# A change to a kernel

A Trainium2 kernel in Tile. Each change is traced through the code before it is run; then its result is given, and at the end why.

## The inputs

From the reference program:

~~~python
kernel_name = 'mk_xattn_seq_d1_seqx_r2_d3dc25'
_drawn_inputs = setup_inputs
def setup_inputs(seed: int=0):
    np.random.seed(seed)
    _w = jnp.asarray
    def _rec_inputs():
        import jax
        import jax.numpy as jnp
        _rk = jax.random.key(seed)
        x = -0.0003929 + 0.9999 * jax.random.normal(jax.random.fold_in(_rk, 1), (8, 512, 1024), jnp.float32)
        _lenS = 512 - jax.random.randint(jax.random.fold_in(_rk, 7), (8,), 0, max(1, 512 // 4) + 1, jnp.int32)
        _lenS2 = 512 - jax.random.randint(jax.random.fold_in(_rk, 8), (8,), 0, max(1, 512 // 4) + 1, jnp.int32)
        _ctx_2048P = jax.random.normal(jax.random.fold_in(_rk, 11), (8, 16, 1024), jnp.float32)
        _ctx_2048c = jax.random.dirichlet(jax.random.fold_in(_rk, 511), 0.3 * jnp.ones((16,), jnp.float32), (8, 512))
        _ctx_2048t = jnp.einsum('bsk,bkd->bsd', _ctx_2048c, _ctx_2048P)
        _ctx_2048t = _ctx_2048t * jax.lax.rsqrt(jnp.mean(jnp.square(_ctx_2048t)) + 1e-12) * 0.953939
        ctx_2048 = 2.81802e-05 + 1.00001 * (_ctx_2048t + 0.3 * jax.random.normal(jax.random.fold_in(_rk, 611), (8, 512, 1024), jnp.float32))
        return (x, ctx_2048)
    x, ctx_2048 = _rec_inputs()
    def _L0_xattn_setup():
        import jax, jax.numpy as jnp
        import numpy as np
        B, C1, C2, N = (8, 512, 512, 1024)
        D = C2 // 8
        key = jax.random.key(seed)
        ks = jax.random.split(key, 8)
        s1 = 1.0 / np.sqrt(C1)
        s2 = 1.0 / np.sqrt(C2)
        return {'x1': jax.random.normal(ks[0], (B, C1, N), jnp.float32), 'x2': jax.random.normal(ks[1], (B, C2, N), jnp.float32), 'Wq': jax.random.uniform(ks[2], (D, C1), jnp.float32, -s1, s1), 'bq': jax.random.uniform(ks[3], (D,), jnp.float32, -s1, s1), 'Wk': jax.random.uniform(ks[4], (D, C2), jnp.float32, -s2, s2), 'bk': jax.random.uniform(ks[5], (D,), jnp.float32, -s2, s2), 'Wv': jax.random.uniform(ks[6], (C1, C2), jnp.float32, -s2, s2), 'bv': jax.random.uniform(ks[7], (C1,), jnp.float32, -s2, s2)}
    _L0_xattn_all = _L0_xattn_setup()
    _L0_xattn_in = {k: v for k, v in _L0_xattn_all.items() if k in ('Wq', 'bq', 'Wk', 'bk', 'Wv', 'bv')}
    del _L0_xattn_all
    return {'x': x, 'ctx_2048': ctx_2048, 'L0_xattn_Wq': _L0_xattn_in['Wq'], 'L0_xattn_bq': _L0_xattn_in['bq'], 'L0_xattn_Wk': _L0_xattn_in['Wk'], 'L0_xattn_bk': _L0_xattn_in['bk'], 'L0_xattn_Wv': _L0_xattn_in['Wv'], 'L0_xattn_bv': _L0_xattn_in['bv']}
def setup_inputs(seed=0):
    import zlib
    import numpy as np
    out = dict(_drawn_inputs(seed))
    spreads = {}
    factors = {'L0_xattn_bq': 2.746, 'L0_xattn_bk': 8.0}
    for name, (base, spread) in spreads.items():
        noise = np.random.default_rng([zlib.crc32(name.encode()), seed]).standard_normal(out[name].shape)
        drawn = base * np.exp(spread * noise) if base else spread * noise
        out[name] = jnp.asarray(drawn.astype(out[name].dtype))
    for name, factor in factors.items():
        out[name] = (out[name] * factor).astype(out[name].dtype)
    return out
~~~

## The kernel

This version passes the check below. Parts that the changes do not touch are left out, as marked.

~~~python
from contextlib import ExitStack
import concourse.bass as bass
import concourse.tile as tile
from concourse import mybir
from concourse.bass import ts
from concourse.bass_isa import ReduceOp
from concourse._compat import with_exitstack
F32 = mybir.dt.float32
AF = mybir.ActivationFunctionType
ALU = mybir.AluOpType
@with_exitstack
def kernel_body(
    ctx: ExitStack,
    tc: tile.TileContext,
    x1: bass.AP,
    x2: bass.AP,
    x2T: bass.AP,
    wqk: bass.AP,
    bqk: bass.AP,
    wvT: bass.AP,
    bv: bass.AP,
    out: bass.AP,
):
    nc = tc.nc
    P = 128
    B, C, N = x1.shape
    D = wqk.shape[3]
    CT = C // P
    H = 512
    MH = N // P // 2
    WARM = 12
    lo, hi = slice(0, D), slice(D, 2 * D)
    const = ctx.enter_context(tc.tile_pool(name="const", bufs=1))
    sb = ctx.enter_context(tc.tile_pool(name="sb", bufs=1))
    dram = ctx.enter_context(
        tc.tile_pool(name="dram", bufs=2, space=bass.MemoryType.DRAM)
    )
    ps_s = ctx.enter_context(
        tc.tile_pool(name="ps_s", bufs=4, space=bass.MemoryType.PSUM)
    )
    ps_a = ctx.enter_context(
        tc.tile_pool(name="ps_a", bufs=1, space=bass.MemoryType.PSUM)
    )
    wqk_sb = const.tile([P, 2, CT, D], F32, name="wqk_sb")
    bqk_sb = const.tile([P, 2], F32, name="bqk_sb")
    wq_sb, wk_sb = wqk_sb[:, 0], wqk_sb[:, 1]
    bq_sb, bk_sb = bqk_sb[:, 0:1], bqk_sb[:, 1:2]
    bv_sb = const.tile([P, CT], F32, name="bv_sb")
    w = {
        k: const.tile([P, 2, C // 2], F32, name=f"w_{k}")
        for k in ("11", "12", "21", "22", "S1", "S2", "S4")
    }
    def load_values():
        for r in range(2):
            for k in range(2):
                nc.sync.dma_start(w[f"{r + 1}{k + 1}"], wvT[r, k])
    def left_sums(a, *ks):
        for k in ks:
            if k == "S3":
                nc.vector.tensor_tensor(a["21"], a["11"], a["21"], ALU.subtract)
                a["S3"] = a["21"]
            elif k == "S4":
                nc.vector.tensor_tensor(a[k], a["12"], a["S2"], ALU.subtract)
            else:
                x, y = {"S1": ("21", "22"), "S2": ("11", "S1")}[k]
                nc.vector.tensor_tensor(a[k], a[x], a[y], ALU.subtract)
    def value_sums(*ks):
        for k in ks:
            out, x, y, op = {
                "S1": ("S1", "21", "22", ALU.add),
                "S2": ("S2", "S1", "11", ALU.subtract),
                "S3": ("21", "11", "21", ALU.subtract),
                "S4": ("S4", "12", "S2", ALU.subtract),
            }[k]
            nc.vector.tensor_tensor(w[out], w[x], w[y], op)
        w["S3"] = w["21"]
    class Batch:
        def __init__(self, b):
            self.b = b
            self.a, self.e, self.t, self.y, self.o = {}, {}, {}, {}, {}
            self.mx, self.top, self.den, self.few, self.rden, self.row = {}, {}, {}, {}, {}, {}
            self.tmp, self.bank = {}, {}
            self.inner = {}
            self.six = 2 <= b < B - 2
            self.one = b >= 1
    def load_x(s, x):
        s.x = sb.tile([P, CT, N], F32, tag="x", name=f"x_{s.b}_{x.tensor.name}")
        for c in range(CT):
            nc.sync.dma_start(s.x[:, c, :], x[s.b, ts(c, P), :])
    def load_a(s, *ks):
        for k in ks:
            s.a[k] = sb.tile(
                [P, MH, C // 2], F32, tag=f"a{k}", name=f"a{k}_{s.b}", bufs=1 + (k[0] == "2")
            )
            nc.sync.dma_start(s.a[k], x2T[s.b, int(k[0]) - 1, int(k[1]) - 1])
    def sum_a(s, *ks):
        for k in ks:
            if k != "S3":
                s.a[k] = sb.tile([P, MH, C // 2], F32, tag=f"a{k}", name=f"a{k}_{s.b}")
        left_sums(s.a, *ks)
    def copied_s4(s):
        s.a["S4"] = sb.tile([P, MH, C // 2], F32, tag="aS4", name=f"aS4_{s.b}")
        nc.scalar.mul(s.a["S4"], s.a["S2"], -1.0)
    def add_s4(s):
        nc.gpsimd.dma_start(s.a["S4"], x2T[s.b, 0, 1], accum_op=ALU.add)
    def begin_s1(s):
        s.a["S1"] = sb.tile([P, MH, C // 2], F32, tag="aS1", name=f"aS1_{s.b}")
        nc.scalar.mul(s.a["S1"], s.a["22"], -1.0)
    def end_s1(s):
        nc.gpsimd.dma_start(s.a["S1"], x2T[s.b, 1, 0], accum_op=ALU.add)
    def negate(s, k):
        if k == "S2":
            s.a[k] = sb.tile([P, MH, C // 2], F32, tag="aS2", name=f"aS2_{s.b}")
        else:
            s.a[k] = s.a["21"]
        nc.scalar.mul(s.a[k], s.a["S1" if k == "S2" else "21"], -1.0)
    def add_11(s, k):
        nc.gpsimd.dma_start(s.a[k], x2T[s.b, 0, 0], accum_op=ALU.add)
    def project(s, nm, w_sb, bank=None):
        if bank:
            ps = ps_a.tile([P, H], F32, tag=bank, name=f"ps_{nm}_{s.b}")
        else:
            ps = ps_s.tile([P, H], F32, tag="s", name=f"ps_{nm}_{s.b}")
        for c in range(CT):
            for h, r in ((0, lo), (1, hi)):
                nc.tensor.matmul(
                    ps[r, :],
                    w_sb[:, c, :],
                    s.x[:, c, ts(h, H)],
                    start=(c == 0),
                    stop=(c == CT - 1),
                )
        return ps
    def queries(s, bank=None):
        ps = project(s, "q", wq_sb, bank)
        s.q = sb.tile([P, N], F32, tag="q", name=f"q_{s.b}", bufs=2)
        def evict():
            halves = ((0, lo, hi), (1, hi, lo))
            for h, r, o in halves:
                nc.scalar.activation(
                    s.q[r, ts(h, H)], ps[r, :], AF.Identity, bias=bq_sb[r, :]
                )
            for h, r, o in halves:
                nc.sync.dma_start(s.q[o, ts(h, H)], s.q[r, ts(h, H)])
        return evict
    def keys(s, bank=None):
        ps = project(s, "k", wk_sb, bank)
        s.k = sb.tile([P, H], F32, tag="k", name=f"k_{s.b}")
        nc.scalar.activation(s.k, ps, AF.Identity, bias=bk_sb)
    def scores(s, h, i, bank=None, parts=(slice(0, 512),)):
        if i == 0:
            s.e[h] = sb.tile([P, 2, MH, H], F32, tag=f"e{h}", name=f"e_{s.b}_{h}")
        e = s.e[h]
        name = f"{s.b}_{h}_{i}"
        ps = [
            ps_a.tile([P, H], F32, tag=f"{bank}{g}", name=f"ps_s{bank}{g}_{name}")
            if bank else ps_s.tile([P, H], F32, tag="s", name=f"ps_s{g}_{name}")
            for g in range(2)
        ]
        def score(n):
            for g, r in ((0, lo), (1, hi)):
                nc.tensor.matmul(
                    ps[g][:, n], s.k[r, ts(i, P)], s.q[r, ts(h, H)][:, n], start=True, stop=True
                )
        for n in parts:
            score(n)
        def copy(*halves):
            for g in halves or range(2):
                nc.scalar.copy(e[:, g, i, :], ps[g])
        copy.ps, copy.score = ps, score
        return copy
    def fold(s, h, i, kind, op):
        e = s.e[h]
        if i == 1:
            s.mx[h] = sb.tile([P, 2, H], F32, tag="fold", name=f"{kind}_{s.b}_{h}", bufs=2)
        f = s.mx[h]
        nc.vector.tensor_tensor(f, e[:, :, 0, :] if i == 1 else f, e[:, :, i, :], op)
    def folds(s, h, kind, op, to=MH):
        for i in range(1, to):
            fold(s, h, i, kind, op)
            yield
    def fold_halves(s, h, op):
        f = s.mx[h]
        nc.vector.tensor_tensor(f[:, 0, :], f[:, 0, :], f[:, 1, :], op)
    def highest(s, h, halves=True):
        if halves:
            fold_halves(s, h, ALU.max)
        s.top[h] = sb.tile([P, H], F32, tag="top", name=f"top_{s.b}_{h}", bufs=2)
        nc.gpsimd.partition_all_reduce(s.top[h], s.mx[h][:, 0, :], P, ReduceOp.max)
    def total(s, h):
        fold_halves(s, h, ALU.add)
        reduce_total(s, h)
    def sum_1(s):
        t = s.t["T3"]
        s.mx[1] = sb.tile([P, 2, H], F32, tag="fold", name=f"sum_{s.b}_1", bufs=2)
        nc.vector.tensor_tensor(s.mx[1], t[:, 0:2, :], t[:, 2:4, :], ALU.add)
        fold_halves(s, 1, ALU.add)
    def total_1(s):
        sum_1(s)
        reduce_total(s, 1)
    def reduce_total(s, h):
        s.den[h] = sb.tile([P, H], F32, tag="den", name=f"den_{s.b}_{h}", bufs=2)
        nc.gpsimd.partition_all_reduce(s.den[h], s.mx[h][:, 0, :], P, ReduceOp.add)
        s.few[h] = sb.tile([P, H // P], F32, tag="few", name=f"few_{s.b}_{h}", bufs=2)
        nc.gpsimd.dma_start(
            s.few[h], s.den[h][0:1, :].rearrange("o (p f) -> o p f", p=P)
        )
    def invert(s, h):
        nc.vector.reciprocal(s.few[h], s.few[h])
        s.row[h] = row = dram.tile([1, H], F32, tag="row", name=f"row_{s.b}_{h}")
        nc.gpsimd.dma_start(row.rearrange("o (p f) -> (o p) f", p=P), s.few[h])
    def spread(s, h):
        s.rden[h] = s.den[h]
        nc.gpsimd.dma_start(s.rden[h], s.row[h].broadcast_to([P, H]))
    def shares(s, h):
        invert(s, h)
        spread(s, h)
    def first_exponentials(s, g, i):
        e = s.e[0][:, g, i, :]
        nc.vector.tensor_tensor(e, e, s.top[0], ALU.subtract)
        nc.scalar.activation(e, e, AF.Exp)
    def lower(s, h, i):
        e = s.e[h][:, :, i, :]
        top = s.top[h].unsqueeze(1).to_broadcast([P, 2, H])
        nc.vector.tensor_tensor(e, e, top, ALU.subtract)
    def lowers(s, h, of, to):
        for i in range(of, to):
            lower(s, h, i)
            yield
    def exponential(s, h, i):
        e = s.e[h][:, :, i, :]
        nc.scalar.activation(e, e, AF.Exp)
    def exponentials(s, h, i):
        lower(s, h, i)
        exponential(s, h, i)
    def right_sums(t, k):
        x, y = {"T1": ("12", "11"), "T2": ("T1", "22"), "T3": ("22", "12")}[k]
        nc.vector.tensor_tensor(t[k], t[x], t[y], ALU.subtract if k == "T1" else ALU.add)
    def open_t(s):
        for n in ("T1", "T2"):
            s.t[n] = sb.tile([P, MH, H], F32, tag=f"e{n}", name=f"e{n}_{s.b}")
        e0, e1 = s.e[0], s.e[1]
        s.t |= {"11": e0[:, 0], "12": e1[:, 0], "21": e0[:, 1], "22": e1[:, 1]}
        s.t["T3"] = s.t["12"]
    def copy_t4(s, parts=(0, 2)):
        if parts[0] == 0:
            s.t["T4"] = sb.tile([P, MH, H], F32, tag="eT4", name=f"eT4_{s.b}")
        t4 = s.t["T4"]
        for i in parts:
            nc.scalar.mul(t4[:, i : i + 2, :], s.t["21"][:, i : i + 2, :], -1.0)
    def add_t4(s):
        t4 = s.t["T4"]
        for i in (0, 2):
            nc.gpsimd.dma_start(t4[:, i : i + 2, :], s.t["T2"][:, i : i + 2, :], accum_op=ALU.add)
    def sum_t3(s, i):
        t3 = s.t["T3"][:, i : i + 2, :]
        nc.gpsimd.dma_start(t3, s.t["22"][:, i : i + 2, :], accum_op=ALU.add)
    def copy_u6(s, j):
        if j == 0:
            s.tmp[6] = sb.tile([P, 2, H], F32, tag="u6", name=f"uy6_{s.b}")
        nc.scalar.copy(s.tmp[6][:, j, :], s.bank["a", j])
    def copy_u1(s, j):
        if j == 0:
            s.tmp[1] = sb.tile([P, 2, H], F32, tag="y22" if s.six else "yT1", name=f"uy1_{s.b}")
        nc.scalar.copy(s.tmp[1][:, j, :], s.bank["a", j])
    def sum_e(s, *ks):
        order = [(k, i) for i in (0, 2) for k in ks]
        for k, i in order if s.b == 0 else sorted(order):
            right_sums({n: v[:, i : i + 2, :] for n, v in s.t.items()}, k)
    def half_sums(s, part, *ks):
        for k in ks:
            right_sums({n: v[:, part, :] for n, v in s.t.items()}, k)
    def parts_6(s, k0):
        def part(j, k):
            nc.tensor.matmul(
                s.bank["a", j], s.a["S2"][:, k, ts(j, P)], s.t["T2"][:, k, :], start=False, stop=False, skip_group_check=True
            )
        if k0 == 0:
            for k in range(2):
                for j in range(2):
                    part(j, k)
            return
        s.tmp[6] = sb.tile([P, 2, H], F32, tag="u6", name=f"uy6_{s.b}")
        for j in range(2):
# ... lines 285 to 287 left out
    def keys_parts(s):
        ps = ps_s.tile([P, H], F32, tag="s", name=f"ps_k_{s.b}")
        s.k = sb.tile([P, H], F32, tag="k", name=f"k_{s.b}")
        def add(*tiles):
            for c in tiles:
                for h, r in ((0, lo), (1, hi)):
                    nc.tensor.matmul(
                        ps[r, :], wk_sb[:, c, :], s.x[:, c, ts(h, H)], start=(c == 0), stop=(c == CT - 1)
                    )
            if c == CT - 1:
                nc.scalar.activation(s.k, ps, AF.Identity, bias=bk_sb)
        return add
    def sum_y(s, k):
        y = s.y
        if k == "T2":
            for n in ("T1", "T2", "T4"):
                y[n] = sb.tile([P, 2, H], F32, tag=f"y{n}", name=f"y{n}_{s.b}")
            nc.vector.tensor_tensor(y["T2"], y["11"], y["T3"], ALU.add)
        else:
            nc.vector.tensor_tensor(y[k], y["22" if k == "T1" else "21"], y["T2"], ALU.subtract)
    HALVES = left, right = slice(0, H // 2), slice(H // 2, H)
    MULT = {
# ... lines 310 to 317 left out
    def o_bank(s, bank):
        return {"a": "c", "c": "a"}[bank] if s.b == B - 1 else bank
    def multiply(s, stage, i, left, right, n_k, hook=None, rows=range(2)):
# ... lines 321 to 326 left out
        for j in rows:
            if opens:
                s.bank[bank, j] = ps_a.tile(
# ... lines 330 to 341 left out
            if i in (1, 6, 5):
                if j == 0:
                    s.tmp[i] = sb.tile([P, 2, H], F32, tag=f"u{i}", name=f"u{stage}{i}_{s.b}")
# ... lines 345 to 347 left out
    def multiply_o1(s):
        for j in range(2):
            s.bank["p", j] = ps = ps_s.tile([P, H], F32, tag="s", name=f"ps_o1{j}_{s.b}")
            for k in range(2):
                nc.tensor.matmul(
                    ps, w["11"][:, k, ts(j, P)], s.y["11"][:, k, :], start=k == 0, stop=False, skip_group_check=True
                )
            s.bank["a", j] = a = ps_a.tile([P, H], F32, tag=f"a{j}", name=f"ps_oa{j}_{s.b}_1")
            nc.scalar.copy(a, ps)
    LEFT = (
# ... lines 358 to 362 left out
    def weave(*streams):
        streams = list(streams)
        while streams:
            for stream in list(streams):
                if next(stream, "end") == "end":
                    streams.remove(stream)
    def singly(*operations):
        for operation in operations:
            operation()
            yield
    def in_turn(*streams):
        for stream in streams:
            yield from stream
    def left_stream(s, i, x, tag):
        v = {f"{p + 1}{q + 1}": x[:, ts(q, MH // 2), ts(p, P)] for p in range(2) for q in range(2)}
        sums = sb.tile([P, 4, MH // 2, P], F32, tag=tag, name=f"aI{i}_{s.b}")
        s.inner[i] = v
        for z, (k, x, y, op) in enumerate(LEFT):
            v[k] = sums[:, z]
            nc.vector.tensor_tensor(v[k], v[x], v[y], op)
            yield
    def inner_left(s, i, x, tag):
        weave(left_stream(s, i, x, tag))
    def right_stream(s, i, x, *tags):
# ... lines 387 to 390 left out
        sums = [sb.tile(shape, F32, tag=t, name=f"eI{i}{t}_{s.b}") for t in tags]
# ... lines 392 to 402 left out
    def inner_right(s, i, x, *tags):
        weave(right_stream(s, i, x, *tags))
    def inner_product(s, i, z, ps, opens, *copies):
        ka, kb, _, _ = MULT[z]
        n_k = s.inner[i][ka].shape[1]
        for k in range(n_k):
# ... lines 409 to 415 left out
            )
        for copy in copies:
            nc.scalar.copy(copy, ps)
    def inner_parts(s, i):
        ks = ("third", "chain") if i in ((1, 6, 7) if s.six else (2, 7)) else ("chain", "third")
        of = {k: ps_s.tile([P, H], F32, tag="s", name=f"ps_i{i}{k}_{s.b}")[:, left] for k in ks}
        return of["chain"], of["third"]
    def left_values(i, k):
        x = w[k]
        inner_w[i] = v = {f"{p + 1}{q + 1}": x[:, q : q + 1, ts(p, P)] for p in range(2) for q in range(2)}
        if i == "o3":
            sums = sb.tile([P, 4, 1, P], F32, tag="aS1", name=f"w_I{k}")
        else:
            sums = const.tile([P, 4, 1, P], F32, name=f"w_I{k}")
        for z, (k, x, y, op) in enumerate(LEFT):
            v[k] = sums[:, z]
            nc.vector.tensor_tensor(v[k], v[x], v[y], op)
            yield
# ... lines 434 to 437 left out
    def multiply_573(s):
        s.inner["o7"], s.inner["o3"] = inner_w["o7"], inner_w["o3"]
        a = [ps_a.tile([P, H], F32, tag=f"a{j}", name=f"ps_oa{j}_{s.b}_7") for j in range(2)]
        chain, third = inner_parts(s, "o7")
        d = [ps_s.tile([P, H], F32, tag="s", name=f"ps_od{j}_{s.b}_3") for j in range(2)]
        for j in range(2):
            s.bank["a", j], s.bank["d", j] = a[j], d[j]
        v = sb.tile([P, H], F32, tag="top", name=f"vo73_{s.b}", bufs=2)
        v7, v3, copy = v[:, left], v[:, right], nc.scalar.copy
        u5 = s.tmp[5] = sb.tile([P, 2, H], F32, tag="u5", name=f"uo5_{s.b}")
        a0, a1, d0, d1 = ([x[:, left], x[:, right]] for x in (*a, *d))
# ... lines 449 to 464 left out
        def add_v(k, v):
            r, h = int(k[0]) - 1, int(k[1]) - 1
            x = s.x[:, 2 * r + 1, ts(h, H)].rearrange("p (a n) -> p a n", a=2)
            nc.vector.tensor_tensor(x, x, v.unsqueeze(1).to_broadcast([P, 2, H // 2]), ALU.add)
        for x in ORDER573:
# ... lines 470 to 484 left out
            elif x[0] == 4:
                part, k = divmod(x[1], 2)
                if x[1] == 2:
                    s.bank["last"] = last = ps_a.tile([P, H], F32, tag="c0", name="ps_last")
# ... lines 489 to 500 left out
            else:
                i, z = f"o{x[0]}", x[1]
                ps, opens, copies = steps[x]
                inner_product(s, i, z, ps, opens)
                for o, of in copies:
                    copy(o, of)
                if x == (7, 7):
# ... lines 508 to 516 left out
    def multiply_57(s, hook):
        s.inner["o7"] = inner_w["o7"]
        on, fresh = o_bank(s, "a"), o_bank(s, "c")
        bank = [ps_a.tile([P, H], F32, tag=f"{fresh}{j}", name=f"ps_o{fresh}{j}_{s.b}_7") for j in range(2)]
        s.bank[fresh, 0], s.bank[fresh, 1] = b0, b1 = bank
        chain, third = inner_parts(s, "o7")
        if s.one:
            v = sb.tile([P, H], F32, tag="top", name=f"vo7_{s.b}", bufs=2)[:, left]
        else:
            v = sb.tile([P, 2, H], F32, tag="aI3", name=f"vo7_{s.b}")[:, 0, left]
        s.tmp[5] = sb.tile([P, 2, H], F32, tag="u5", name=f"uo5_{s.b}")
# ... lines 528 to 556 left out
        def complete():
            b = b1.rearrange("p (a n) -> p a n", a=2)
            nc.vector.tensor_tensor(b, b, v.unsqueeze(1).to_broadcast([P, 2, H // 2]), ALU.add)
        return complete
    def multiply_seeded(s, i, v_tag, hooks={}, bank=None):
        bank = bank or MULT[i][2]
        def fresh(j):
            s.bank[bank, j] = ps = ps_a.tile(
                [P, H], F32, tag=f"{bank}{j}", name=f"ps_y{bank}{j}_{s.b}_{i}"
            )
            return ps
        b0 = fresh(0)
        chain, third = inner_parts(s, i)
        if v_tag == "top" or s.b == B - 1 and v_tag == "r":
            v = sb.tile([P, H], F32, tag="top", name=f"v{i}_{s.b}", bufs=2)[:, left]
        else:
            v = sb.tile([P, 2, H], F32, tag=v_tag, name=f"v{i}_{s.b}")[:, 0, left]
        seeded = s.six and i == 5
        if seeded:
            nc.scalar.copy(third, s.v6)
        def step(z, ps, opens, out=None, of=None):
            inner_product(s, i, z, ps, opens)
            if out is not None:
                nc.scalar.copy(out, of)
            if z in hooks:
                hooks[z]()
        step(1, chain, True, b0[:, left], chain)
        step(7, third, not seeded, v, third)
        if s.six and i == 6:
            s.v6 = v
        b1 = fresh(1)
# ... lines 588 to 592 left out
        def complete(b1=b1):
            b = b1.rearrange("p (a n) -> p a n", a=2)
            nc.vector.tensor_tensor(b, b, v.unsqueeze(1).to_broadcast([P, 2, H // 2]), ALU.add)
# ... lines 596 to 608 left out
    def multiply_41(s):
        s.inner["o1"] = inner_w["o1"]
        last = s.b == B - 1
        *inner, four0, four1 = (
            ps_s.tile([P, H], F32, tag="s", name=f"ps_i4{k}_{s.b}")
# ... lines 614 to 616 left out
        c, a = (
            [ps_a.tile([P, H], F32, tag=f"{k}{j}", name=f"ps_o{k}{j}_{s.b}_1") for j in range(2)] for k in (to, grow)
# ... lines 619 to 621 left out
        if last:
            v = sb.tile([P, H], F32, tag="top", name=f"v41_{s.b}", bufs=2)
        else:
            v = sb.tile([P, 2, H], F32, tag="r", name=f"v41_{s.b}")[:, 0]
# ... lines 626 to 635 left out
        else:
            chain, third = inner[0][:, left], inner[1][:, left]
            if s.six:
                nc.scalar.mul(third, s.v6, -1.0)
            steps = {
                (4, 1): (chain, True, [(f0[0], chain)]),
                (4, 7): (third, not s.six, [(v4, third)]),
                (4, 5): (chain, False, [(f0[1], chain)]),
                (4, 4): (f1[0], False, [(f1[1], chain)]),
# ... lines 645 to 657 left out
        def complete(b1, v):
            b = b1.rearrange("p (a n) -> p a n", a=2)
            nc.vector.tensor_tensor(b, b, v.unsqueeze(1).to_broadcast([P, 2, H // 2]), ALU.add)
        for i, z, *ks in (ORDER41_6, ORDER41_7)[s.b - B + 2] if s.b >= B - 2 else ORDER41:
            ps, opens, copies = steps[i, z]
            n_k = s.inner[i]["11"].shape[1]
            ka, kb, _, _ = MULT[z]
            for k in ks or range(n_k):
                nc.tensor.matmul(
                    ps,
                    s.inner[i][ka][:, k, :],
                    s.inner[i, "t"][kb][:, k, :],
                    start=opens and k == 0,
                    stop=z in (2, 3, 4) and k == n_k - 1,
                    skip_group_check=True,
                )
            for o, x in copies if k == n_k - 1 else ():
                copy(o, x)
            if (i, z) == ("o1", 3):
                complete(c[1], v1)
                for j in range(2):
                    copy(a[j], c[j])
                yield
        complete(four1, v4)
    def join_67(s):
        nc.vector.tensor_tensor(s.tmp[6], s.tmp[6], s.tmp[7], ALU.add)
    def copy_7(s, j):
        if j == 0:
            s.tmp[7] = sb.tile([P, 2, H], F32, tag="u1", name=f"uy7_{s.b}")
        nc.scalar.mul(s.tmp[7][:, j, :], s.bank["c", j], -1.0)
    def evict_t3(s):
        s.y["T3"] = y = sb.tile([P, 2, H], F32, tag="y12", name=f"yT3_{s.b}")
        for j in range(2):
            nc.vector.tensor_tensor(
                y[:, j, :], s.tmp[7][:, j, :], s.bank["c", j], ALU.subtract
            )
    def scale_y(s, *ks):
        for k in ks:
            rden = s.rden[k in ("T3", "22")].unsqueeze(1).to_broadcast([P, 2, H])
            nc.vector.tensor_tensor(s.y[k], s.y[k], rden, ALU.mult)
    RESULT = {"11": ("c", 1), "22": ("c", 5), "12": ("a", None), "21": ("c", 6)}
    def evict_y(s, k):
        bank, add = RESULT[k]
        if k == "21" and s.one:
            bank = "four"
        if k == "22":
            bank, add = "a", 6
        s.y[k] = y = sb.tile([P, 2, H], F32, tag=f"y{k}", name=f"y{k}_{s.b}")
        for j in (1, 0) if bank == "four" else range(2):
            if k == "21":
                nc.vector.tensor_tensor(y[:, j, :], s.tmp[add][:, j, :], s.bank[bank, j], ALU.subtract)
            else:
                nc.vector.tensor_tensor(y[:, j, :], s.bank[bank, j], s.tmp[add][:, j, :], ALU.add)
    def block(s, k, x):
        r, h = int(k[0]) - 1, int(k[1]) - 1
        return x[s.b, 2 * r * P : 2 * (r + 1) * P, ts(h, H)].rearrange("(t p) n -> p t n", p=P)
    def add_x1(s, k):
        nc.gpsimd.dma_start(s.tmp[RESULT[k][1]], block(s, k, x1), accum_op=ALU.add)
    def with_x1(s, k, j):
        r, h = int(k[0]) - 1, int(k[1]) - 1
        x = s.x[:, 2 * r + j, ts(h, H)]
        nc.vector.tensor_tensor(x, x, s.tmp[6 if k == "21" else 5][:, j, :], ALU.add)
    def evict_o(s, k, hook=None, rows=range(2)):
        bank, add = RESULT[k] if k != "11" else ("c" if s.one else "p", None)
        if bank != "p":
            bank = o_bank(s, bank)
        if s.b == B - 1 and k == "12":
            bank = "d"
        r, h = int(k[0]) - 1, int(k[1]) - 1
        def bias(j):
            return bv_sb[:, 2 * r + j : 2 * r + j + 1]
        if s.b == B - 1:
            for j in rows:
                o = s.x[:, 2 * r + j, ts(h, H)]
                nc.vector.scalar_tensor_tensor(o, s.bank[bank, j], bias(j), o, ALU.add, ALU.add)
                nc.sync.dma_start(out[s.b, ts(2 * r + j, P), ts(h, H)], o)
            return
        if add is None:
            o = sb.tile([P, 2, H], F32, tag="u1" if k == "11" else "r", name=f"r{k}_{s.b}")
            for j in range(2):
                nc.scalar.activation(o[:, j, :], s.bank[bank, j], AF.Identity, bias=bias(j))
                if hook:
                    hook(j)
        else:
            u = s.tmp[add]
            o = sb.tile([P, 2, H], F32, tag="y12", name=f"o{k}_{s.b}") if k == "21" else u
            for j in range(2):
                nc.vector.scalar_tensor_tensor(
                    o[:, j, :], s.bank[bank, j], bias(j), u[:, j, :], ALU.add, ALU.add
                )
        def leave():
            if k != "21":
                nc.gpsimd.dma_start(o, block(s, k, x1), accum_op=ALU.add)
            nc.sync.dma_start(block(s, k, out), o)
        if hook is None and k in ("12", "22"):
            return leave
        leave()
    def last_left(s, second=False):
        o = s.x[:, 3, left]
        if second:
            nc.vector.tensor_tensor(o, o, s.bank["last"][:, left], ALU.add)
            nc.sync.dma_start(out[s.b, ts(3, P), left], o)
        else:
            nc.vector.scalar_tensor_tensor(o, s.bank["a", 1][:, left], bv_sb[:, 3:4], o, ALU.add, ALU.add)
    def finish(s):
        for j, n in ((0, slice(0, H)), (1, right)):
            o = s.x[:, 2 + j, n]
            nc.vector.scalar_tensor_tensor(o, s.bank["a", j][:, n], bv_sb[:, 2 + j : 3 + j], o, ALU.add, ALU.add)
            nc.sync.dma_start(out[s.b, ts(2 + j, P), n], o)
    def add_tile(s, h, i):
        nc.gpsimd.dma_start(s.mx[h], s.e[h][:, :, i, :], accum_op=ALU.add)
    def copy_first(s, h):
        s.mx[h] = sb.tile([P, 2, H], F32, tag="fold", name=f"sum_{s.b}_{h}", bufs=2)
        nc.scalar.copy(s.mx[h], s.e[h][:, :, 0, :])
    def sums(s, h):
        for i in range(1, MH):
            fold(s, h, i, "sum", ALU.add)
        total(s, h)
    def head_queries(s, x_sb, h, n, bank=None):
        if bank:
            ps = ps_a.tile([P, H], F32, tag=bank, name=f"ps_q_{s.b}_{h}")
        else:
            ps = ps_s.tile([P, H], F32, tag="s", name=f"ps_q_{s.b}_{h}")
        def add(*tiles):
            for c in tiles:
                for r in (lo, hi):
                    nc.tensor.matmul(
                        ps[r, n], wq_sb[:, c, :], x_sb[:, c, ts(h, H)][:, n], start=(c == 0), stop=(c == CT - 1)
                    )
            if c == CT - 1:
                nc.scalar.activation(s.q[:, ts(h, H)][:, n], ps[:, n], AF.Identity, bias=bq_sb)
        return add
    def head_keys(s, n, bank):
        ps = ps_a.tile([P, H], F32, tag=bank, name=f"ps_k{bank}_{s.b}")
        def add(*tiles):
            for c in tiles:
                for h, r in ((0, lo), (1, hi)):
                    nc.tensor.matmul(
                        ps[r, n], wk_sb[:, c, :], s.x[:, c, ts(h, H)][:, n], start=(c == 0), stop=(c == CT - 1)
                    )
            if c == CT - 1:
                nc.scalar.activation(s.k[:, n], ps[:, n], AF.Identity, bias=bk_sb)
        return add
    def head(s):
        s.q = sb.tile([P, N], F32, tag="q", name=f"q_{s.b}", bufs=2)
        s.k = sb.tile([P, H], F32, tag="k", name=f"k_{s.b}")
        x1_sb = sb.tile([P, CT, N], F32, tag="x", name="x1_head")
        x2_sb = sb.tile([P, 2, MH, H], F32, tag="e1", name="x2_head")
        s.x = x2_sb.rearrange("p a (b t) n -> p (a b) (t n)", t=2)
        nc.gpsimd.dma_start(bqk_sb, bqk)
        nc.gpsimd.dma_start(bv_sb, bv)
        for i in range(2):
            nc.scalar.dma_start(wqk_sb[:, i], wqk[:, i])
        warm = const.tile([P, P], F32, name="warm")
        nc.vector.memset(warm, 0.0)
        ps = ps_a.tile([P, H], F32, tag="a0", name="ps_warm")
        for _ in range(WARM):
            nc.tensor.matmul(ps[:, 0:P], warm, warm, start=True, stop=True)
        for c in range(CT):
            nc.sync.dma_start(x1_sb[:, c, 0:H], x1[s.b, ts(c, P), 0:H])
        for n in HALVES:
            for c in range(CT):
                to, of = (
                    x.rearrange("p (h n) -> p h n", h=2)[:, :, n]
                    for x in (s.x[:, c, :], x2[s.b, ts(c, P), :])
                )
                nc.sync.dma_start(to, of)
        nc.scalar.activation(warm[:, 0:1], warm[:, 0:1], AF.Exp)
        for c in (0, 2):
            nc.sync.dma_start(
                x1_sb[:, c : c + 2, H:N], x1[s.b, c * P : (c + 2) * P, H:N].rearrange("(t p) n -> p t n", p=P)
            )
        load_a(s, "21", "22", "11", "12")
        load_values()
        tiles = range(CT)
        head_queries(s, x1_sb, 0, slice(0, H), "c1")(*tiles)
        head_keys(s, left, "c0")(*tiles)
        more_keys = head_keys(s, right, "a0")
        more_keys(0)
        s.mx[0] = f = sb.tile([P, 2, H], F32, tag="fold", name=f"max_{s.b}_0", bufs=2)
        copies = [scores(s, 0, 0)]
        more_keys(1, 2)
        copies.append(scores(s, 0, 1))
        for g in range(2):
            nc.scalar.copy(s.e[0][:, g, 0, :], copies[0].ps[g])
            nc.vector.tensor_tensor(f[:, g, :], s.e[0][:, g, 0, :], copies[1].ps[g], ALU.max)
        fold_halves(s, 0, ALU.max)
        more_keys(3)
        copies[1]()
        more_queries = [head_queries(s, x1_sb, 1, n) for n in HALVES]
        more_queries[0](0, 1)
        for i, bank in ((2, "a"), (3, "c")):
            copy = scores(s, 0, i, bank)
            for g in range(2):
                nc.vector.tensor_tensor(f[:, 0, :], f[:, 0, :], copy.ps[g], ALU.max)
            if i == 2:
                copy()
        copy(0)
        nc.vector.tensor_copy(s.e[0][:, 1, 3, :], copy.ps[1])
        highest(s, 0, halves=False)
        sum_a(s, "S1")
        more_queries[0](2, 3)
        more_queries[1](*tiles)
        load_x(states[1], x1)
        copies = [scores(s, 1, 0, parts=(left,)), scores(s, 1, 1, "c", parts=(left,))]
        for copy in copies:
            copy.score(right)
        copies.append(scores(s, 1, 2))
        for g in range(2):
            for i in range(MH):
                first_exponentials(s, g, i)
        for copy in copies:
            copy()
        fold(s, 0, 1, "sum", ALU.add)
        fold(s, 0, 2, "sum", ALU.add)
        fold(s, 1, 1, "max", ALU.max)
    def head_second(s, n):
        scores(s, 1, 3)()
        fold(s, 1, 2, "max", ALU.max)
        value_sums("S1", "S2")
        fold(s, 1, 3, "max", ALU.max)
        queries(n)()
        load_x(n, x2)
        highest(s, 1)
        sum_a(s, "S2")
        for i in range(MH - 1):
            exponentials(s, 1, i)
    def scores_and(n, h, i_bank, bank, project):
        for i in range(MH):
            if n.b == B - 1 and h == 0 and i == 3:
                scores(n, h, i, "a")()
            else:
                scores(n, h, i, bank if i == i_bank else None)()
        return project()
    def nothing():
        pass
    def period(s, n, nn, nnn):
        late = s.b >= 1
        five = late and n is not None
        def first(i, rows=range(2)):
            multiply(s, "y", i, s.a, s.t, MH, rows=rows)
        def second(i):
            if i == 1:
                multiply_o1(s)
            else:
                multiply(s, "o", i, w, s.y, 2)
        def next_queries():
            evict = queries(nn, "c0")
            load_x(nn, x2)
            if late:
                return evict
            evict()
        def next_keys():
            keys(nn)
            if nnn:
                load_x(nnn, x1)
        def scores_0():
            then = scores_and(n, 0, 1, "c", next_queries if nn else nothing)
            if s.six:
                copy_u6(s, 0)
                copy_u6(s, 1)
                nc.gpsimd.dma_start(s.tmp[6], s.tmp[1], accum_op=ALU.add)
                add_t4(s)
                weave(folds(n, 0, "max", ALU.max), right_stream(s, 7, s.t["T3"], "yT1", "yT2"))
                highest(n, 0)
            elif s.b:
                weave(right_stream(s, 7, s.t["T3"], "yT1", "yT2"), folds(n, 0, "max", ALU.max))
                highest(n, 0)
            return then
        def add_exponential(i):
            exponential(n, 0, i)
            add_tile(n, 0, i)
        def while_11(j):
            if not five:
                if j:
                    early_s2()
            elif j == 0 and nn:
                add_exponential(3)
        def while_57(j):
            if nn:
                exponential(n, 1, j)
            elif j == 0:
                add_exponential(3)
            else:
                exponential(n, 1, 0)
        def early_s2():
            negate(n, "S2")
            add_11(n, "S2")
        def first_sum():
            copy_first(n, 0)
            add_tile(n, 0, 1)
        if not s.t:
            open_t(s)
        if s.b == 0:
            multiply(s, "y", 1, s.a, s.t, MH, hook=lambda: negate(s, "S3"))
            add_11(s, "S3")
            head_second(s, n)
            half_sums(s, slice(0, 1), "T1", "T2")
            half_sums(s, slice(1, 2), "T1", "T2")
            exponentials(s, 1, MH - 1)
            half_sums(s, slice(2, 3), "T1", "T2")
            copied_s4(s)
            add_s4(s)
            copy_t4(s)
            half_sums(s, slice(3, 4), "T1", "T2")
            fold(s, 0, 3, "sum", ALU.add)
            load_a(n, "11")
            weave(left_stream(s, 5, s.a["S1"], "i2"))
            first(2)
            total(s, 0)
            evict_y(s, "11")
            more_keys = keys_parts(n)
            more_keys(0, 1, 2, 3)
            load_x(nn, x1)
            parts_6(s, 0)
            parts_6(s, 2)
            sum_e(s, "T3")
            weave(right_stream(s, 5, s.t["T1"], "y21", "u5"))
            total_1(s)
            add_t4(s)
            load_a(n, "21", "22")
            scores_0()
            shares(s, 0)
            weave(left_stream(s, 7, s.a["S3"], "yT4"), right_stream(s, 7, s.t["T3"], "yT1", "yT2"))
            complete_5 = multiply_seeded(s, 5, "r")
            weave(left_stream(s, 3, s.a["S4"], "aI3"), right_stream(s, 3, s.t["22"], "eT1"))
            complete_5()
            complete_7 = multiply_seeded(s, 7, "y12")
            fold(n, 0, 1, "max", ALU.max)
            fold(n, 0, 2, "max", ALU.max)
            complete_7()
            copy_7(s, 0)
            fold(n, 0, 3, "max", ALU.max)
            highest(n, 0)
            shares(s, 1)
            complete_3 = multiply_seeded(s, 3, "r", {7: lambda: copy_7(s, 1)}, "c")
            join_67(s)
            evict_y(s, "22")
            lower(n, 0, 0)
            lower(n, 0, 1)
            complete_3()
            evict_t3(s)
            weave(left_stream(s, 4, s.a["22"], "a12"), right_stream(s, 4, s.t["T4"], "eT2"))
            scale_y(s, "11", "T3", "22")
        else:
            complete_1 = multiply_seeded(s, 1, "y11", {4: lambda: copied_s4(s)} if s.b > 1 else {})
            early = s.b > 1 and n is not None
            complete_1()
            sum_e(s, *(("T2",) if early else ("T1", "T2")))
            sums_5 = (
                left_stream(s, 5, s.a["S1"], "i2"),
                right_stream(s, 5, s.t["T1"], "aI3" if s.six else "y21", "u1"),
            )
            if not early:
                sum_t3(s, 0)
                sum_t3(s, 2)
            if n:
                for leave in s.leave:
                    leave()
            if n and not early:
                invert(s, 0)
            if s.b > 1:
                add_s4(s)
            if s.six:
                weave(left_stream(s, 6, s.a["S2"], "i2"), right_stream(s, 6, s.t["T2"], "yT2", "y21"))
            else:
                if s.b == 1:
                    weave(sums_5[0], left_values("o1", "11"))
                weave(*sums_5)
            if n is None:
                weave(left_stream(s, 7, s.a["S3"], "yT4"))
            complete_2 = multiply_seeded(
                s, 2, "yT1" if s.six else "y22", {5: lambda: copy_u1(s, 0), 4: lambda: copy_u1(s, 1)}
            )
            if n is None:
                copy_t4(s)
                add_t4(s)
                inner_left(s, 4, s.a["22"], "a12")
            if s.b > 1:
                total_1(s)
            complete_2()
            evict_y(s, "11")
            if early or n is None:
                invert(s, 0)
            if n is None:
                spread(s, 0)
            if s.six:
                multiply_seeded(s, 6, "top", {6: lambda: copy_t4(s, (0,)), 4: lambda: copy_t4(s, (2,))})
            else:
                if n:
                    copy_t4(s)
                    add_t4(s)
                first(6)
            if n:
                weave(left_stream(s, 7, s.a["S3"], "yT4"))
            if s.six:
                weave(*sums_5)
            else:
                if s.b == 1:
                    sum_a(s, "S4")
                    total_1(s)
            if n:
                if nn is None:
                    spread(s, 0)
                evict_q = scores_0()
                if nn:
                    spread(s, 0)
            if n is None:
                weave(right_stream(s, 7, s.t["T3"], "yT1", "yT2"), left_stream(s, 3, s.a["S4"], "aI3"))
            complete_5 = multiply_seeded(
                s, 5, "r" if s.six else "top", {6: evict_q} if five and nn else {}, "a"
            )
            complete_5()
            if s.b > 1:
                shares(s, 1)
            if n is None:
                for leave in s.leave:
                    leave()
            if n:
                sums_3 = right_stream(s, 3, s.t["22"], "eT1")
                next(sums_3)
                if s.b == 1:
                    shares(s, 1)
                weave(left_stream(s, 3, s.a["S4"], "aI3"), sums_3)
# ... lines 1082 to 1111 left out
        if n:
# ... lines 1113 to 1118 left out
            else:
                scores(n, 1, 0)()
                scores(n, 1, 1)()
                third = scores(n, 1, 2, "a")
                third(0)
                scores(n, 1, 3)()
                third(1)
            if s.b == 0:
# ... lines 1127 to 1289 left out
_OUT = (8, 512, 1024)
def kernel(x, ctx_2048, L0_xattn_Wq, L0_xattn_bq, L0_xattn_Wk, L0_xattn_bk, L0_xattn_Wv, L0_xattn_bv):
# ... lines 1292 to 1306 left out
    for name, a in laid.items():
        a = _np.ascontiguousarray(a)
        arrays[f"in_{name}_dram"] = a
        args.append(nc.dram_tensor(f"in_{name}_dram", a.shape, mybir.dt.from_np(a.dtype), kind="ExternalInput").ap())
    args.append(nc.dram_tensor("out_0_dram", _OUT, F32, kind="ExternalOutput").ap())
# ... lines 1312 to 1316 left out
~~~

## The check

Each version is built for the chip and then run in the instruction-level simulator with its race detector on. The run must end, and the outputs must be finite and agree with the reference within bounds. A version can fail by a data race, a semaphore race, a deadlock, NaN or inf, wrong values, a read of memory that it has not written, or a refusal by the build. The simulator fills memory that was never written with NaN and refuses most reads of bytes that still belong to an earlier tile. Tile gives a tile its slot at its first write; tiles of one tag take their slots in the order in which the code first writes them, while other ready work may be reordered; a deadlock over slots is found when the kernel is built.

## Change 1, to the kernel above

~~~diff
--- before.py
+++ after.py
@@ -81,7 +81,7 @@
             self.mx, self.top, self.den, self.few, self.rden, self.row = {}, {}, {}, {}, {}, {}
             self.tmp, self.bank = {}, {}
             self.inner = {}
-            self.six = 2 <= b < B - 2
+            self.six = 2 <= b < B - 1
             self.one = b >= 1
     def load_x(s, x):
         s.x = sb.tile([P, CT, N], F32, tag="x", name=f"x_{s.b}_{x.tensor.name}")
~~~

### Trace

1. One hunk, `self.six = 2 <= b < B - 1` in `Batch.__init__`. With B = 8, the flag was true for b = 2..5 and becomes true for b = 2..6. Only batch 6 changes, in the period with s = 6, n = 7, nn = None. Tags touched include "top", "u6", "y22", "yT1", "yT2", "y21", "aI3", "i2", "r"; PSUM tags a0, a1 and "s". No shape changes.

2. Entry to period 6. `early = s.b > 1 and n is not None` is true both before and after, so `sum_e` still writes only T2 and T1/T3 come from left-out lines. `five` is true, and `five and nn` is falsy, so the hooks of product 5 are `{}`. `evict_q` is None and is never called.

3. Product 6. Before, `first(6)` ran, preceded by `copy_t4` and `add_t4`. Now `multiply_seeded(s, 6, "top", {6: ..., 4: ...})` runs, whose hooks call `copy_t4` for (0,) and (2,). Its inner operands come from `left_stream(s, 6, s.a["S2"], "i2")` and `right_stream(s, 6, s.t["T2"], "yT2", "y21")`, issued before product 2. `scores_0` later calls `add_t4(s)` once in its six branch. T4 is therefore negated once and added once. That closes.

4. Is `s.tmp[6]` defined? The old path filled it inside `multiply`. The new path fills it through `copy_u6(s, 0)` and `copy_u6(s, 1)`, reading `s.bank["a", j]`. The DMA then adds `s.tmp[1]`, written by the `copy_u1` hooks of product 2 under tag "y22", which follows the same flag. Product 2's v then uses "yT1", so those two do not share a slot.

5. What happens on bank "a" between product 6 and `copy_u6`? `scores_and(n, 0, 1, "c", ...)` runs first, and for n.b = 7 it takes `if n.b == B - 1 and h == 0 and i == 3: scores(n, h, i, "a")()`. Batches 2..5 never meet this branch, since their n.b is at most 6. `ps_a` has bufs=1, so the scores' a0 and a1 tiles are first written while product 6 still has unread results there.

6. Does that overwrite product 6, or lock? The score matmul cannot obtain a0 until the earlier tile is released, and release waits for `copy_u6`, so no overwrite follows. `copy_u6` needs only the finished product 6 and a "u6" slot; it reads nothing from the i == 3 scores. The activation copy of those scores comes earlier in the code, but it is not ready, while `copy_u6` is ready work that may move ahead. Order in a0 is then product 6, score 3, product 5. No cycle is printed, though this depends on that reordering.

7. Could the "u6" slot itself depend on those scores? Its previous holder belongs to batch 5, read by `evict_o`. Nothing printed ties it to n's scores.

8. Tag "top", bufs=2. v6 is written first, then `s.top[0]` of batch 7 by `highest(n, 0)`. v6 is read by `nc.scalar.copy(third, s.v6)` in product 5 and again by `nc.scalar.mul(third, s.v6, -1.0)` in `multiply_41`. A third "top" tile needs one of the two slots. top[0] is freed by the lowers of batch 7, which need only scores and the maximum. The order in lines 1082 to 1118 and in part of `multiply_41` is left out, so no cycle can be shown.

9. Seeded accumulation. The Trainium skill's PSUM page says that engine writes leave `has_written` alone and a matmul without first_mm adds only where the bit is set. `third` is the left half of an "s" bank. Printed earlier users of "s" cover the left columns with start=True (scores of 512, chain and third halves). Bank "a" has just received full-width scores with start=True. Seeds are therefore added to.

10. `multiply_41` picks ORDER41_6 at b = 6. The step table makes (4, 7) open as `not s.six`, and the negated v6 seeds third before the loop, so any order sees the seed first. The order's contents are left out.

11. Weighing: the riskiest new access is the batch-7 score write to a0/a1 ahead of `copy_u6`. It is closed by `nc.scalar.copy(s.tmp[6][:, j, :], s.bank["a", j])` needing nothing from that score. A slot cycle there or on "top" is the remaining possibility; a pass is somewhat more likely.

Verdict before the run: it passes the check (chance of passing: 56 in 100).

### Result

The version deadlocked.

~~~text
DeadlockException: Deadlock detected!
Tile ps_sa0_7_0_3_3602 (needed by I-3604, InstMatmult from kernel.py::162) is waiting for a slot of tag 'a0' of pool 'ps_a' (bufs=1); all of that tag's slots are held by ps_ya0_6_6_3540.
If the tiles on a line above must be live at the same time, raise bufs= for their tag or give some of them another tag.
  line 1312, in kernel: with _tile.TileContext(nc) as tc:
~~~

## Trying a fix

The message names `ps_sa0_7_0_3`, batch 7's score tile of h = 0, i = 3, waiting for the one slot of 'a0'; its holder `ps_ya0_6_6` is product 6 of batch 6. Steps 5 and 6 name this pair but rely on `copy_u6` moving ahead. `scores_and` writes score 3 and its activation copies before `scores_0` calls `copy_u6`, the printed evacuation of product 6. The score waits for the release and, very likely, `copy_u6` stays behind the score's copies in ScalarE order. The flag set this off: `first(6)` evacuated bank "a" inside `multiply`, while the six path leaves it full across all scores. Score 3 must therefore stay off bank "a". Tag "s", which batches 2 to 5 already use there, supplies that without moving product 6's copies.

~~~diff
--- before.py
+++ after.py
@@ -885,8 +885,5 @@
     def scores_and(n, h, i_bank, bank, project):
         for i in range(MH):
-            if n.b == B - 1 and h == 0 and i == 3:
-                scores(n, h, i, "a")()
-            else:
-                scores(n, h, i, bank if i == i_bank else None)()
+            scores(n, h, i, bank if i == i_bank else None)()
         return project()
     def nothing():
~~~

Scores 0, 2 and 3 take six "s" tiles in turn over four slots, and score 3 waits only for the copies of score 0. Then `copy_u6` frees a0 and a1 before product 5 asks for them, as in batches 2 to 5. A second fault may hide behind this one: v6 holds a "top" slot until `multiply_41`, and the batch 6 branches and `ORDER41_6` are left out. A pass is moderately likely. Chance of passing: 60 in 100.

The patched version passed the check.

The run confirms that moving batch 7's score 3 off bank "a" ends the wait and that batch 6 can take the six path; the patched version was not run on a chip. For the check, the patch cures the fault and keeps the whole change. Score 3 gives up a bank apart from "s", and now waits for an "s" slot. Copying product 6 out before score 3 is another place, untested. Why `copy_u6` stayed behind remains open.

## Why change 1 failed

The deciding rule, from the message and the code: a single slot stays held until its tile's last reader, and a reader that its engine's order keeps behind copies that wait for the blocked write cannot be moved ahead of it. Before the change, batches 2 to 5 took the six path, with a successor of at most 6, so their score 3 used `ps_s`. Batch 6 took `first(6)`, where `multiply` creates `s.tmp[i]` before `scores_0`, although its copy line is left out.

On a chip. The build stops while the instructions are being ordered, so no program exists and nothing reaches a chip.

The trace in hindsight. Step 5 found the exact pair of tiles, and step 6 dismissed it: "it is not ready, while `copy_u6` is ready work that may move ahead". That took for granted that `copy_u6` could pass the score's copies in ScalarE order. The printed order already showed the danger: `then = scores_and(...)` precedes `copy_u6(s, 0)`, and the i == 3 branch applies to batch 7 alone.

Step 11 repeats the error by calling the access "closed by" a copy that stands after the blocked write. Step 7's finding on "u6" and step 8's doubt about "top" are settled by the patched version: it keeps `six` true at batch 6 and passes, so neither tag locks there.

To carry over. When a flag widens a path to one more batch, check each tag of that path, in SBUF or in PSUM, for a tile whose first write stands in the code before the last read of a tile whose slot it needs; a tag with a single slot shows this soonest. Do not close such an inversion on the hope that the later read will be moved ahead.
